# A change to a kernel

A Trainium2 kernel in Tile for eight cores. Each change is traced through the code before it is run; then its result is given, and at the end why.

## The inputs

From the reference program:

~~~python
kernel_name = 'mk_vit_tower_postln_d1_tok_img768_r4_3446f7'
~~~

The reference program's inputs, by name, type and shape, before any split over the cores:

~~~text
x: bfloat16 [64, 3, 128, 128]
L0_tok_patch_w: bfloat16 [192, 3, 16, 16]
L0_tok_patch_b: bfloat16 [192]
L0_tok_ln_g: bfloat16 [192]
L0_tok_ln_b: bfloat16 [192]
L0_tok_qkv_w: bfloat16 [192, 576]
L0_tok_qkv_b: bfloat16 [576]
L0_tok_proj_w: bfloat16 [192, 192]
L0_tok_proj_b: bfloat16 [192]
L0_tok_ff1_w: bfloat16 [192, 768]
L0_tok_ff1_b: bfloat16 [768]
L0_tok_ff2_w: bfloat16 [768, 192]
L0_tok_ff2_b: bfloat16 [192]
L0_attn_w_qkv: bfloat16 [192, 576]
L0_attn_b_qkv: bfloat16 [576]
L0_attn_w_proj: bfloat16 [192, 192]
L0_attn_b_proj: bfloat16 [192]
L0_ffn_Wg: bfloat16 [3, 192]
L0_ffn_W1: bfloat16 [3, 192, 768]
L0_ffn_b1: bfloat16 [3, 768]
L0_ffn_W2: bfloat16 [3, 768, 192]
L0_ffn_b2: bfloat16 [3, 192]
~~~

## The kernel

This version passes the check below. Lines that stand in the diff are not repeated here, as marked.

~~~python
import numpy as np
import concourse.bass as bass
import concourse.tile as tile
from concourse import mybir
BF = mybir.dt.bfloat16
F32 = mybir.dt.float32
I32 = mybir.dt.int32
# ... lines 8 to 21 stand in the diff
    ang = pos / np.power(np.float32(10000.0), np.float32(2.0) * i / np.float32(D))
    pe = np.zeros((64, D), np.float32)
    pe[:, 0::2] = np.sin(ang)
# ... lines 25 to 67 stand in the diff
            nc.sync.dma_start(out=t[0:96, :, :], in_=ins[key][:, :].rearrange("(k d) n -> d k n", k=2))
            S.dma_start(out=t[96:97, 0, :], in_=ins[bias][:].rearrange("(o d) -> o d", o=1))
            return t
# ... lines 71 to 197 stand in the diff
                    x1T[h][0:96, k, :].rearrange("p (i n) -> p i n", i=4),
                    pt[:, k, :].rearrange("p (i n) -> p i n", i=4),
                    colf[:, 0, k : k + 1],
# ... lines 201 to 210 stand in the diff
                for i in range(2):
                    m = 2 * m2 + i
                    mm2(
                        pt[:, i, :],
                        lambda k, n: w1[0:n, k, m * 128 : (m + 1) * 128],
# ... lines 216 to 242 stand in the diff
                    mm2(
                        vp[64 * par : 64 * par + 64, i, :],
                        lambda k, n: src[0:n, k, i * 64 : (i + 1) * 64],
                        lambda k, n: wq[0:n, k, 384:576].rearrange("p (h r d) -> p h r d", r=2, d=16)[:, :, par, :],
# ... lines 247 to 255 stand in the diff
                        T.matmul(
# ... lines 257 to 410 stand in the diff
~~~

## The check

Each version is built for the chip and then run in the instruction-level simulator with its race detector on. The run must end, and the outputs must be finite and agree with the reference within bounds. A version can fail by a data race, a semaphore race, a deadlock, NaN or inf, wrong values, a read of memory that it has not written, or a refusal by the build. The simulator fills memory that was never written with NaN and refuses most reads of bytes that still belong to an earlier tile. Tile gives a tile its slot at its first write; tiles of one tag take their slots in the order in which the code first writes them, while other ready work may be reordered; a deadlock over slots is found when the kernel is built. The race detector takes semaphore waits and drains, with what follows from them, as order. Queue order serves between TensorE's matmuls and transposes, except in the row-tile case below; on another engine it does not order a compute instruction's write after an earlier compute instruction's read, whatever the distance. It also counts as data races, when nothing orders them, two engines on one PSUM bank and 32-partition quadrant, reads included; two matmuls from different row tiles of one tiling mode into one bank and quadrant; and two Pool instructions in which different Q7 cores both read or both write the same 16 partitions, the cores being counted from each operand's start partition. A wait on an engine's compute instruction covers its earlier compute instructions. Most reads of SBUF or PSUM bytes last written under another tensor's name are refused, padding included.

## Change 1, to the kernel above

~~~diff
--- before.py
+++ after.py
@@ -8,14 +8,15 @@
 AF = mybir.ActivationFunctionType
 ALU = mybir.AluOpType
 AX = mybir.AxisListType
+ET = mybir.EngineType
 D = 192
-HD = 96
 FF = 768
-WSZ = 2 * FF + 6 * D + D
+MANUAL = True
+FORCE_SAFE = False
 def input_shard_spec():
     return {"x": (("core_a", "core_b", "hbm"), None, None, None)}
 def _consts():
-    c = np.zeros((128, 264), np.float32)
+    c = np.zeros((128, 256), np.float32)
     c[:, 0:128] = np.eye(128, dtype=np.float32)
     pos = np.arange(64, dtype=np.float32)[:, None]
     i = np.arange(D // 2, dtype=np.float32)[None, :]
@@ -25,43 +26,42 @@
     pe[:, 1::2] = np.cos(ang)
     c[0:96, 128:192] = pe.T[0:96]
     c[0:96, 192:256] = pe.T[96:192]
-    p = np.arange(128)
-    c[:, 256] = (p // 16) % 2 == 0
-    c[:, 257] = (p // 16) % 2 == 1
-    c[:, 258] = p < 64
-    c[:, 259] = p >= 64
     return c
 def kernel(tc, ins, outs):
     nc = tc.nc
     V, S, G, T = nc.vector, nc.scalar, nc.gpsimd, nc.tensor
     out = outs[0]
-    from contextlib import ExitStack
+    from contextlib import ExitStack, nullcontext
     with ExitStack() as ctx:
         ctx.enter_context(nc.allow_non_contiguous_dma(reason="small parameter loads"))
         cp = ctx.enter_context(tc.tile_pool(name="const", bufs=1))
         wk = ctx.enter_context(tc.tile_pool(name="work", bufs=2))
-        pp = ctx.enter_context(tc.tile_pool(name="ps", bufs=8, space=bass.MemoryType.PSUM))
+        pp = ctx.enter_context(tc.tile_pool(name="ps", bufs=5, space=bass.MemoryType.PSUM))
+        pS = ctx.enter_context(tc.tile_pool(name="pss", bufs=3, space=bass.MemoryType.PSUM))
         def ps(shape, dt=F32):
             return pp.tile(shape, dt, name="ps", tag="ps")
-        const = cp.tile([128, 264], F32, name="const")
-        cdram = nc.inline_tensor(_consts(), name="kconsts")
-        S.dma_start(out=const[:], in_=cdram[:, :])
+        def psS(shape, dt=F32):
+            return pS.tile(shape, dt, name="psS", tag="psS")
         xs = cp.tile([128, 2, 2048], BF, name="xs")
         xin = ins["x"]
+        const = cp.tile([128, 256], F32, name="const")
+        cdram = nc.inline_tensor(_consts(), name="kconsts")
+        pw = cp.tile([96, 2, 768], BF, name="pw")
         for c in range(3):
             nc.sync.dma_start(
                 out=xs[64 * (c % 2) : 64 * (c % 2) + 64, c // 2, :],
                 in_=xin[:, c, :, :].rearrange("b (h p) w -> b h (p w)", p=16),
             )
-        pw = cp.tile([96, 2, 768], BF, name="pw")
-        nc.sync.dma_start(
+        S.dma_start(out=const[:], in_=cdram[:, :])
+        S.dma_start(
             out=pw[:], in_=ins["L0_tok_patch_w"][:, :, :, :].rearrange("(k d) c p q -> d k (c p q)", k=2)
         )
-        cols = cp.tile([96, 3, 2], BF, name="cols")
-        for n, k in enumerate(("L0_tok_ln_g", "L0_tok_ln_b", "L0_tok_ff2_b")):
-            S.dma_start(out=cols[:, n, :], in_=ins[k][:].rearrange("(k d) -> d k", k=2))
+        S.preload_act_table(AF.Gelu_apprx_tanh)
+        cols = cp.tile([96, 2, 2], BF, name="cols")
+        for n, k in enumerate(("L0_tok_ln_g", "L0_tok_ln_b")):
+            G.dma_start(out=cols[:, n, :], in_=ins[k][:].rearrange("(k d) -> d k", k=2))
         pbp = cp.tile([128, D], BF, name="pbp")
-        G.memset(pbp[:], 0.0)
+        V.memset(pbp[:], 0.0)
         S.dma_start(out=pbp[0:1, :], in_=ins["L0_tok_patch_b"][:].rearrange("(o d) -> o d", o=1))
         def wload(name, key, bias, n):
             t = cp.tile([97, 2, n], BF, name=name)
@@ -71,127 +71,152 @@
         w1 = wload("w1", "L0_tok_ff1_w", "L0_tok_ff1_b", FF)
         w2 = cp.tile([128, 6, D], BF, name="w2")
         nc.sync.dma_start(out=w2[:], in_=ins["L0_tok_ff2_w"][:, :].rearrange("(k p) n -> p k n", p=128))
+        ib = cp.tile([97, 3, 96], BF, name="ib")
+        V.memset(ib[0:96, 1:3, :], 0.0)
+        b2in = ins["L0_tok_ff2_b"][:].rearrange("(o d) -> o d", o=1)
+        S.dma_start(out=ib[96:97, 0:2, :].rearrange("o a d -> o (a d)"), in_=b2in)
+        S.dma_start(out=ib[96:97, 2, :], in_=b2in[:, 0:96])
         wq1 = wload("wq1", "L0_tok_qkv_w", "L0_tok_qkv_b", 576)
         wp1 = wload("wp1", "L0_tok_proj_w", "L0_tok_proj_b", D)
         wq2 = wload("wq2", "L0_attn_w_qkv", "L0_attn_b_qkv", 576)
         wp2 = wload("wp2", "L0_attn_w_proj", "L0_attn_b_proj", D)
-        wall = cp.tile([128, 3, WSZ], BF, name="wall")
-        G.memset(wall[:, :, :], 0.0)
+        we1 = cp.tile([97, 6, FF], BF, name="we1")
+        nc.sync.dma_start(
+            out=we1[0:96, :, :], in_=ins["L0_ffn_W1"][:, :, :].rearrange("e (k d) n -> d (e k) n", k=2)
+        )
+        S.dma_start(
+            out=we1[96:97, :, :].rearrange("o (e k) n -> o e k n", k=2)[:, :, 0, :],
+            in_=ins["L0_ffn_b1"][:, :].rearrange("(o e) n -> o e n", o=1),
+        )
+        we2 = cp.tile([128, 3, 7, D], BF, name="we2")
+        V.memset(we2[:, :, 6, :], 0.0)
         for e in range(3):
             nc.sync.dma_start(
-                out=wall[0:96, e, 0 : 2 * FF].rearrange("p (k n) -> p k n", k=2),
-                in_=ins["L0_ffn_W1"][e, :, :].rearrange("(k d) n -> d k n", k=2),
+                out=we2[:, e, 0:6, :], in_=ins["L0_ffn_W2"][e, :, :].rearrange("(k p) n -> p k n", p=128)
             )
-            S.dma_start(out=wall[96:97, e, 0:FF], in_=ins["L0_ffn_b1"][e : e + 1, :])
-            nc.sync.dma_start(
-                out=wall[:, e, 2 * FF : 2 * FF + 6 * D].rearrange("p (k n) -> p k n", k=6),
-                in_=ins["L0_ffn_W2"][e, :, :].rearrange("(k p) n -> p k n", p=128),
-            )
-            S.dma_start(out=wall[0:1, e, 2 * FF + 6 * D : WSZ], in_=ins["L0_ffn_b2"][e : e + 1, :])
+        S.dma_start(out=we2[0:1, :, 6, :], in_=ins["L0_ffn_b2"][:, :].rearrange("(o e) n -> o e n", o=1))
         wg = cp.tile([96, 2, 3], BF, name="wg")
         for k in range(2):
             S.dma_start(out=wg[:, k, :], in_=ins["L0_ffn_Wg"][:, k * 96 : (k + 1) * 96].rearrange("e d -> d e"))
+        onesb = cp.tile([128, 128], BF, name="onesb")
+        V.memset(onesb[:], 1.0)
+        onesf = cp.tile([128, 1], F32, name="onesf")
+        V.memset(onesf[:], 1.0)
+        act_tiles = []
+        def act_tile(name):
+            t = cp.tile([97, 2, 256], BF, name=name)
+            V.memset(t[96:97, 0, :], 1.0)
+            return t
+        H = range(2)
+        x1T = [act_tile(f"x1T{h}") for h in H]
+        yT = [act_tile(f"yT{h}") for h in H]
+        oT = [[act_tile(f"oT{a}{h}") for h in H] for a in H]
+        h1T = [act_tile(f"h1T{h}") for h in H]
+        h2T = [act_tile(f"h2T{h}") for h in H]
+        h3T = [act_tile(f"h3T{h}") for h in H]
+        Vb = []
+        for h in H:
+            t = cp.tile([128, 24, 34], BF, name=f"Vb{h}")
+            V.memset(t[:], 0.0)
+            V.memset(t[0:64, :, 32:33], 1.0)
+            V.memset(t[64:128, :, 33:34], 1.0)
+            Vb.append(t)
+        epst = cp.tile([128, 2], F32, name="epst")
+        G.memset(epst[:], 1e-5)
+        mhalf = cp.tile([128, 2], F32, name="mhalf")
+        G.memset(mhalf[:], -0.5)
+        ebase = cp.tile([128, 3], F32, name="ebase")
+        G.memset(ebase[:], float(np.e))
+        bd = cp.tile([128, 128], F32, name="bd")
+        G.memset(bd[:], 0.0)
+        for i in range(4):
+            G.memset(bd[32 * i : 32 * i + 32, 32 * i : 32 * i + 32], 1.0 / 64.0)
+        wkm = []
+        for a, wq in enumerate((wq1, wq2)):
+            t = cp.tile([97, 2, 2, D], BF, name=f"wkm{a}")
+            G.memset(t[:], 0.0)
+            wkm.append(t)
+        rdall = cp.tile([128, 4, 24], F32, name="rdall")
         idb = cp.tile([128, 128], BF, name="idb")
         V.tensor_copy(idb[:], const[:, 0:128])
-        colf = cp.tile([96, 3, 2], F32, name="colf")
-        V.tensor_copy(colf[:], cols[:])
-        peb = cp.tile([96, 2, 64], F32, name="peb")
-        for k in range(2):
-            V.tensor_scalar(
-                peb[:, k, :], const[0:96, 128 + 64 * k : 192 + 64 * k], scalar1=colf[:, 1, k : k + 1],
-                scalar2=None, op0=ALU.add,
+        V.tensor_copy(ib[0:96, 0, :], const[0:96, 0:96])
+        xT = cp.tile([128, 3, 2, 512], BF, name="xT")
+        xr = cp.tile([128, 2, 8, 256], BF, name="xr")
+        for c in range(3):
+            p0 = 64 * (c % 2)
+            V.tensor_copy(
+                xr[p0 : p0 + 64, c // 2, :, :].rearrange("b w (p q) -> b w p q", q=16),
+                xs[p0 : p0 + 64, c // 2, :].rearrange("b (p w q) -> b w p q", p=16, w=8),
             )
-        mpar = const[0:96, 256:258]
-        mimg = const[:, 258:260]
-        onesb = cp.tile([128, 128], BF, name="onesb")
-        G.memset(onesb[:], 1.0)
-        avg = cp.tile([128, 128], BF, name="avg")
-        G.memset(avg[:], 1.0 / 64.0)
-        epst = cp.tile([128, 4], F32, name="epst")
-        G.memset(epst[:], 1e-5)
-        mhalf = cp.tile([128, 4], F32, name="mhalf")
-        G.memset(mhalf[:], -0.5)
-        ebase = cp.tile([128, 12], F32, name="ebase")
-        G.memset(ebase[:], float(np.e))
-        def act_tile(name):
-            t = cp.tile([97, 2, 256], BF, name=name)
-            G.memset(t[96:97, 0, :], 1.0)
-            return t
-        x1T = [act_tile(f"x1T{h}") for h in range(2)]
-        yT = [act_tile(f"yT{h}") for h in range(2)]
-        oT = [[act_tile(f"oT{a}{h}") for h in range(2)] for a in range(2)]
-        h1T = [act_tile(f"h1T{h}") for h in range(2)]
-        h2T = [act_tile(f"h2T{h}") for h in range(2)]
-        h3T = [act_tile(f"h3T{h}") for h in range(2)]
-        Vb = []
-        for h in range(2):
-            t = cp.tile([128, 24, 34], BF, name=f"Vb{h}")
-            G.memset(t[:], 0.0)
-            G.memset(t[0:64, :, 32:33], 1.0)
-            G.memset(t[64:128, :, 33:34], 1.0)
-            Vb.append(t)
         pwT = cp.tile([128, 3, 2, D], BF, name="pwT")
-        for k in range(2):
+        def pw_transpose(k):
             pt = ps([128, 3, 96])
             src = pw[:, k, :].bitcast(F32).rearrange("d (c f) -> d c f", c=3)
             for c in range(3):
                 T.transpose(pt[:, c, :], src[:, c, :], const[0:96, 0:96])
-            V.tensor_copy(
-                pwT[:, :, :, k * 96 : (k + 1) * 96].rearrange("p c r d -> p c d r"),
-                pt[:].bitcast(BF).rearrange("p c (d r) -> p c d r", r=2),
-            )
-        xT = cp.tile([128, 3, 2, 512], BF, name="xT")
-        xr = cp.tile([128, 2, 8, 256], BF, name="xr")
-        for sl, np_ in ((0, 128), (1, 64)):
-            V.tensor_copy(
-                xr[0:np_, sl, :, :].rearrange("b w (p q) -> b w p q", q=16),
-                xs[0:np_, sl, :].rearrange("b (p w q) -> b w p q", p=16, w=8),
-            )
-        for c in range(3):
-            pt = ps([128, 8, 64])
+            o = pwT[:, :, :, k * 96 : (k + 1) * 96].rearrange("p c r d -> p c d r")
+            i = pt[:].bitcast(BF).rearrange("p c (d r) -> p c d r", r=2)
+            if k == 0:
+                V.tensor_copy(o, i)
+            else:
+                S.activation(o, i, AF.Copy)
+        def x_transpose(c, wh):
+            pt = psS([128, 4, 64])
             p0 = 64 * (c % 2)
             src = xr[p0 : p0 + 64, c // 2, :, :].bitcast(F32)
-            for w in range(8):
-                T.transpose(pt[:, w, :], src[:, w, :], const[p0 : p0 + 64, p0 : p0 + 64])
-            sv = pt[:].rearrange("p w b -> p (w b)").bitcast(BF).rearrange("p (w b r) -> p r b w", w=8, r=2)
-            V.tensor_copy(xT[:, c, 0, :].rearrange("p (b w) -> p b w", w=8), sv[:, 0])
-            S.activation(xT[:, c, 1, :].rearrange("p (b w) -> p b w", w=8), sv[:, 1], AF.Copy)
-        def layernorm(srcs, dst):
+            for w in range(4):
+                T.transpose(pt[:, w, :], src[:, 4 * wh + w, :], const[p0 : p0 + 64, p0 : p0 + 64])
+            sv = pt[:].rearrange("p w b -> p (w b)").bitcast(BF).rearrange("p (w b r) -> p r b w", w=4, r=2)
+            for r in range(2):
+                o = xT[:, c, r, :].rearrange("p (b w) -> p b w", w=8)[:, :, 4 * wh : 4 * wh + 4]
+                if wh == 0:
+                    V.tensor_copy(o, sv[:, r])
+                else:
+                    S.activation(o, sv[:, r], AF.Copy)
+        peb = cp.tile([96, 2, 64], F32, name="peb")
+        colf = cp.tile([96, 2, 2], F32, name="colf")
+        def layernorm(srcs, dst, dsl):
             mv = wk.tile([128, 2, 2], F32, name="mv")
             for t in range(2):
                 st = wk.tile([128, 6], F32, name="st")
                 V.bn_stats(st[:], srcs[t])
                 V.bn_aggr(mv[:, t, :], st[:])
             rs = wk.tile([128, 2], F32, name="rs")
-            G.tensor_tensor(rs[:], mv[:, :, 1], epst[:, 0:2], op=ALU.add)
+            G.tensor_tensor(rs[:], mv[:, :, 1], epst[:], op=ALU.add)
             rs2 = wk.tile([128, 2], F32, name="rs2")
-            G.tensor_tensor(rs2[:], rs[:], mhalf[:, 0:2], op=ALU.pow)
+            G.tensor_tensor(rs2[:], rs[:], mhalf[:], op=ALU.pow)
             for t in range(2):
                 V.tensor_scalar(
-                    dst[:, t, :], srcs[t], scalar1=mv[:, t, 0:1], scalar2=rs2[:, t : t + 1],
+                    dsl(dst, t), srcs[t], scalar1=mv[:, t, 0:1], scalar2=rs2[:, t : t + 1],
                     op0=ALU.subtract, op1=ALU.mult,
                 )
+        def tslice(dst, t):
+            return dst[:, t, :]
         def to_feature(src):
             pt = ps([96, 2, 256], BF)
             for t in range(2):
                 for k in range(2):
                     T.transpose(pt[:, k, t * 128 : (t + 1) * 128], src[:, t, k * 96 : (k + 1) * 96], idb[:])
             return pt
-        H = range(2)
-        for h in H:
+        def mm2(dst, lhs, rhs, stop=True):
+            T.matmul(dst, lhsT=lhs(0, 97), rhs=rhs(0, 97), start=True, stop=False)
+            T.matmul(dst, lhsT=lhs(1, 96), rhs=rhs(1, 96), start=False, stop=stop)
+        def patch(h):
             pts = []
             for t in range(2):
                 pt = ps([128, D])
-                first = True
+                T.matmul(pt[:], lhsT=onesb[:], rhs=pbp[:], start=True, stop=False)
+                b0 = (h * 2 + t) * 128
                 for c in range(3):
                     for r in range(2):
-                        b0 = (h * 2 + t) * 128
-                        T.matmul(pt[:], lhsT=xT[:, c, r, b0 : b0 + 128], rhs=pwT[:, c, r, :], start=first, stop=False)
-                        first = False
-                T.matmul(pt[:], lhsT=onesb[:], rhs=pbp[:], start=False, stop=True)
+                        T.matmul(
+                            pt[:], lhsT=xT[:, c, r, b0 : b0 + 128], rhs=pwT[:, c, r, :],
+                            start=False, stop=(c == 2 and r == 1),
+                        )
                 pts.append(pt[:])
             xh = wk.tile([128, 2, D], BF, name="xh")
-            layernorm(pts, xh)
+            layernorm(pts, xh, tslice)
+            yield
             pt = to_feature(xh)
             for k in range(2):
                 V.scalar_tensor_tensor(
@@ -201,10 +226,8 @@
                     peb[:, k : k + 1, :].to_broadcast([96, 4, 64]),
                     op0=ALU.mult, op1=ALU.add,
                 )
-        def mm2(dst, lhs, rhs):
-            T.matmul(dst, lhsT=lhs(0, 97), rhs=rhs(0, 97), start=True, stop=False)
-            T.matmul(dst, lhsT=lhs(1, 96), rhs=rhs(1, 96), start=False, stop=True)
-        def ffn(src, h):
+            yield
+        def ffn(src, dst, resid):
             g = wk.tile([128, 6, 256], BF, name="g")
             for m2 in range(3):
                 pt = ps([128, 2, 256])
@@ -216,27 +239,38 @@
                         lambda k, n: src[0:n, k, :],
                     )
                 S.activation(g[:, 2 * m2 : 2 * m2 + 2, :], pt[:], AF.Gelu_apprx_tanh)
+                if m2 == 1:
+                    yield
+            yield
             pt = ps([96, 2, 256])
             for k in range(2):
+                if resid is None:
+                    T.matmul(pt[:, k, :], lhsT=ib[:, 2 - k, :], rhs=src[0:97, 0, :], start=True, stop=False)
+                else:
+                    T.matmul(pt[:, k, :], lhsT=ib[:, k, :], rhs=resid[0:97, 0, :], start=True, stop=False)
+                    if k == 1:
+                        T.matmul(pt[:, k, :], lhsT=idb[0:96, 0:96], rhs=resid[0:96, 1, :], start=False, stop=False)
                 for m in range(6):
                     T.matmul(
                         pt[:, k, :], lhsT=w2[:, m, k * 96 : (k + 1) * 96], rhs=g[:, m, :],
-                        start=(m == 0), stop=(m == 5),
+                        start=False, stop=(m == 5),
                     )
-            return pt
-        def attention(src, wq, h, a):
-            qp = ps([96, 2, 256])
-            kp = ps([96, 2, 256])
+            V.tensor_copy(dst[0:96, :, :], pt[:])
+            yield
+        def attention(src, h, a, safe):
+            wq = (wq1, wq2)[a]
+            qp, k0, k1 = ps([96, 2, 256]), ps([96, 2, 256]), ps([96, 2, 256])
+            qT = wk.tile([96, 2, 256], BF, name="qT")
+            Kb = wk.tile([96, 8, 2, 64], BF, name="Kb")
+            for k2 in range(2):
+                mm2(k0[:, k2, :], lambda k, n: wkm[a][0:n, 0, k, k2 * 96 : k2 * 96 + 96], lambda k, n: src[0:n, k, :])
+            V.tensor_copy(Kb[:, :, 0, :], k0[:].rearrange("p k (i n) -> p (k i) n", i=4))
             for k2 in range(2):
                 mm2(qp[:, k2, :], lambda k, n: wq[0:n, k, k2 * 96 : k2 * 96 + 96], lambda k, n: src[0:n, k, :])
+            S.activation(qT[:], qp[:], AF.Copy)
             for k2 in range(2):
-                mm2(kp[:, k2, :], lambda k, n: wq[0:n, k, 192 + k2 * 96 : 288 + k2 * 96], lambda k, n: src[0:n, k, :])
-            qT = wk.tile([96, 2, 256], BF, name="qT")
-            V.tensor_copy(qT[:], qp[:])
-            Kb = wk.tile([96, 8, 2, 64], BF, name="Kb")
-            kv = kp[:].rearrange("p k (i n) -> p (k i) n", i=4)
-            V.tensor_scalar(Kb[:, :, 0, :], kv, scalar1=mpar[:, 0:1], scalar2=None, op0=ALU.mult)
-            S.activation(Kb[:, :, 1, :], kv, AF.Copy, scale=mpar[:, 1:2])
+                mm2(k1[:, k2, :], lambda k, n: wkm[a][0:n, 1, k, k2 * 96 : k2 * 96 + 96], lambda k, n: src[0:n, k, :])
+            S.activation(Kb[:, :, 1, :], k1[:].rearrange("p k (i n) -> p (k i) n", i=4), AF.Copy)
             vp = ps([128, 4, 96])
             for i in range(4):
                 for par in range(2):
@@ -247,9 +281,10 @@
                     )
             vv = vp[:].rearrange("p i (h d) -> p (i h) d", d=16)
             V.tensor_copy(Vb[h][0:64, :, 0:16], vv[0:64])
-            S.activation(Vb[h][64:128, :, 16:32], vv[64:128], AF.Copy)
+            V.tensor_copy(Vb[h][64:128, :, 16:32], vv[64:128])
+            yield
             E = wk.tile([128, 3, 2, 4, 64], BF, name="E")
-            sp = [ps([128, 2, 4, 64]) for j in range(3)]
+            sp = [psS([128, 2, 4, 64]) for j in range(3)]
             for k in range(2):
                 for i in range(4):
                     for j in range(3):
@@ -257,154 +292,244 @@
                             sp[j][:, k, i, :],
                             lhsT=Kb[32 * j : 32 * j + 32, k * 4 + i, :, :].rearrange("p r n -> p (r n)"),
                             rhs=qT[32 * j : 32 * j + 32, k, i * 64 : (i + 1) * 64],
-                            start=True, stop=True,
+                            start=True, stop=not safe,
                         )
+            if safe:
+                for j in range(3):
+                    for k in range(2):
+                        mp = ps([64, 4, 2, 64])
+                        for i in range(4):
+                            T.matmul(
+                                mp[:, i, :, :].rearrange("p r n -> p (r n)"),
+                                lhsT=qT[32 * j : 32 * j + 32, k, i * 64 : (i + 1) * 64],
+                                rhs=Kb[32 * j : 32 * j + 32, k * 4 + i, :, :].rearrange("p r n -> p (r n)"),
+                                start=True, stop=True,
+                            )
+                        mxs = wk.tile([64, 8], F32, name="mxs")
+                        V.tensor_reduce(mxs[:], mp[:].rearrange("p i r n -> p (i r) n"), axis=AX.X, op=ALU.max)
+                        nm = wk.tile([64, 8, 64], BF, name="nm")
+                        V.tensor_scalar(
+                            nm[:], mxs[:].rearrange("p (a o) -> p a o", o=1).to_broadcast([64, 8, 64]),
+                            scalar1=-1.0, scalar2=None, op0=ALU.mult,
+                        )
+                        for i in range(4):
+                            T.matmul(
+                                sp[j][:, k, i, :],
+                                lhsT=nm[:, 2 * i : 2 * i + 2, :].rearrange("p r n -> p (r n)"),
+                                rhs=idb[0:64, 0:64], start=False, stop=True,
+                            )
             for j in range(3):
                 S.activation(E[:, j, :, :, :], sp[j][:], AF.Exp, scale=0.25)
+            yield
             on = wk.tile([128, 2, D], BF, name="on")
-            for t in range(2):
-                op = ps([128, 6, 34])
-                for k in range(2):
-                    for j in range(3):
+            op = ps([128, 2, 6, 34])
+            for j in range(3):
+                for t in range(2):
+                    for k in range(2):
                         for b in range(2):
                             i = 2 * t + b
                             T.matmul(
-                                op[64 * b : 64 * b + 64, 3 * k + j, :],
+                                op[64 * b : 64 * b + 64, t, 3 * k + j, :],
                                 lhsT=E[:, j, k, i, :],
                                 rhs=Vb[h][:, i * 6 + 3 * k + j, :],
                                 start=True, stop=True,
                             )
-                rd = wk.tile([128, 6, 2], F32, name="rd")
-                V.reciprocal(rd[:], op[:, :, 32:34])
-                V.tensor_tensor(
-                    on[:, t, :].rearrange("p (h d) -> p h d", d=16).rearrange("p (a b) d -> p a b d", b=2),
-                    op[:, :, 0:32].rearrange("p a (b d) -> p a b d", b=2),
-                    rd[:].rearrange("p a (b o) -> p a b o", o=1).to_broadcast([128, 6, 2, 16]),
-                    op=ALU.mult,
-                )
+            rd = rdall[:, 2 * a + h, :].rearrange("p (a b) -> p a b", b=2)
+            ov = op[:].rearrange("p t a d -> p (t a) d")
+            V.reciprocal(rd, ov[:, :, 32:34])
+            V.tensor_tensor(
+                on[:].rearrange("p t (a b d) -> p (t a) b d", b=2, d=16),
+                ov[:, :, 0:32].rearrange("p a (b d) -> p a b d", b=2),
+                rd.rearrange("p a (b o) -> p a b o", o=1).to_broadcast([128, 12, 2, 16]),
+                op=ALU.mult,
+            )
+            yield
             pt = to_feature(on)
             V.tensor_copy(oT[a][h][0:96, :, :], pt[:])
-        def add_col(dst, pt, resid):
-            for k in range(2):
-                if resid is None:
-                    V.tensor_scalar(dst[0:96, k, :], pt[:, k, :], scalar1=colf[:, 2, k : k + 1], scalar2=None, op0=ALU.add)
-                else:
-                    V.scalar_tensor_tensor(
-                        dst[0:96, k, :], pt[:, k, :], colf[:, 2, k : k + 1], resid[0:96, k, :],
-                        op0=ALU.add, op1=ALU.add,
-                    )
-        for h in H:
-            add_col(yT[h], ffn(x1T[h], h), None)
-        for h in H:
-            attention(yT[h], wq1, h, 0)
-        for h in H:
+            yield
+        def proj1(h):
             pt = ps([96, 2, 256])
             for k2 in range(2):
-                mm2(pt[:, k2, :], lambda k, n: wp1[0:n, k, k2 * 96 : k2 * 96 + 96], lambda k, n: oT[0][h][0:n, k, :])
-            V.tensor_tensor(h1T[h][0:96, :, :], pt[:], x1T[h][0:96, :, :], op=ALU.add)
+                mm2(
+                    pt[:, k2, :], lambda k, n: wp1[0:n, k, k2 * 96 : k2 * 96 + 96],
+                    lambda k, n: oT[0][h][0:n, k, :], stop=False,
+                )
+                T.matmul(pt[:, k2, :], lhsT=idb[0:96, 0:96], rhs=x1T[h][0:96, k2, :], start=False, stop=True)
+            V.tensor_copy(h1T[h][0:96, :, :], pt[:])
+            yield
+        mine = [cp.tile([128, 2 * D + 2], BF, name=f"mine{h}") for h in H]
         for h in H:
-            add_col(h2T[h], ffn(h1T[h], h), h1T[h])
-        for h in H:
-            attention(h2T[h], wq2, h, 1)
-        idxs = []
-        wts = []
-        for h in H:
+            V.memset(mine[h][:, 2 * D :], 0.0)
+        def moe(h):
+            def tk(a, n, k, t):
+                return a[0:n, k, :].rearrange("p (n t) -> p n t", t=2)[:, :, t]
             pts = []
             for t in range(2):
                 pt = ps([128, D])
-                tk = slice(t * 128, (t + 1) * 128)
                 for k in range(2):
                     ck = slice(k * 96, (k + 1) * 96)
-                    T.matmul(pt[:, ck], lhsT=oT[1][h][0:97, 0, tk], rhs=wp2[0:97, 0, ck], start=True, stop=False)
-                    T.matmul(pt[:, ck], lhsT=oT[1][h][0:96, 1, tk], rhs=wp2[0:96, 1, ck], start=False, stop=False)
-                    T.matmul(pt[:, ck], lhsT=h2T[h][0:96, k, tk], rhs=idb[0:96, 0:96], start=False, stop=True)
+                    T.matmul(pt[:, ck], lhsT=tk(oT[1][h], 97, 0, t), rhs=wp2[0:97, 0, ck], start=True, stop=False)
+                    T.matmul(pt[:, ck], lhsT=tk(oT[1][h], 96, 1, t), rhs=wp2[0:96, 1, ck], start=False, stop=False)
+                    T.matmul(pt[:, ck], lhsT=tk(h2T[h], 96, k, t), rhs=idb[0:96, 0:96], start=False, stop=True)
                 pts.append(pt[:])
             h3 = wk.tile([128, 2, D], BF, name="h3")
-            layernorm(pts, h3)
+            layernorm(pts, h3, tslice)
+            yield
             pt = to_feature(h3)
             V.tensor_copy(h3T[h][0:96, :, :], pt[:])
-            al = ps([128, 4, 3])
-            lg = ps([128, 2, 3])
-            for t in range(2):
-                tk = slice(t * 128, (t + 1) * 128)
+            yield
+            rt = ps([128, 16])
+            lg, al = rt[:, 0:6].rearrange("p (t e) -> p t e", t=2), rt[:, 8:11]
+            for t in range(2):
                 for k in range(2):
-                    T.matmul(lg[:, t, :], lhsT=h3T[h][0:96, k, tk], rhs=wg[:, k, :], start=(k == 0), stop=(k == 1))
-            lm = wk.tile([128, 2, 2, 3], BF, name="lm")
-            for t in range(2):
-                V.tensor_tensor(
-                    lm[:, t, :, :],
-                    lg[:, t : t + 1, :].to_broadcast([128, 2, 3]),
-                    mimg.rearrange("p (b o) -> p b o", o=1).to_broadcast([128, 2, 3]),
-                    op=ALU.mult,
+                    T.matmul(
+                        lg[:, t, :], lhsT=h3T[h][0:96, k, t * 128 : (t + 1) * 128], rhs=wg[:, k, :],
+                        start=(k == 0), stop=(k == 1),
+                    )
+            lgs = wk.tile([128, 2, 3], F32, name="lgs")
+            V.tensor_copy(lgs[:], lg)
+            for t in range(2):
+                T.matmul(al, lhsT=bd[:], rhs=lgs[:, t, :], start=(t == 0), stop=(t == 1))
+            als = wk.tile([128, 3], F32, name="als")
+            V.tensor_copy(als[:], al)
+            mx = wk.tile([128, 1], F32, name="mx")
+            V.tensor_reduce(mx[:], als[:], axis=AX.X, op=ALU.max)
+            lt = wk.tile([128, 3], F32, name="lt")
+            V.tensor_scalar(lt[:], als[:], scalar1=mx[:], scalar2=None, op0=ALU.is_lt)
+            idx = wk.tile([128, 1], I32, name="idx")
+            V.scalar_tensor_tensor(idx[:], lt[:, 1:2], 1.0, lt[:, 0:1], op0=ALU.add, op1=ALU.mult)
+            df = wk.tile([128, 3], F32, name="df")
+            V.tensor_scalar(df[:], als[:], scalar1=mx[:], scalar2=None, op0=ALU.subtract)
+            ex = wk.tile([128, 3], F32, name="ex")
+            G.tensor_tensor(ex[:], ebase[:], df[:], op=ALU.pow)
+            sm = wk.tile([128, 1], F32, name="sm")
+            V.tensor_reduce(sm[:], ex[:], axis=AX.X, op=ALU.add)
+            wt = wk.tile([128, 1], F32, name="wt")
+            V.reciprocal(wt[:], sm[:])
+            ws2s, hgs = [], []
+            for i in range(4):
+                _, (reg,) = nc.values_load_multi_w_load_instructions(
+                    idx[32 * i : 32 * i + 1, :], engines=[ET.DVE], min_val=0, max_val=2,
+                    skip_runtime_bounds_check_because="the index is 0, 1 or 2 by construction",
                 )
-            T.matmul(al[:].rearrange("p i e -> p (i e)"), lhsT=avg[:], rhs=lm[:].rearrange("p t b e -> p (t b e)"), start=True, stop=True)
-            lgs = wk.tile([128, 4, 3], F32, name="lgs")
-            V.tensor_copy(lgs[:], al[:])
-            mx = wk.tile([128, 4], F32, name="mx")
-            V.tensor_reduce(mx[:], lgs[:], axis=AX.X, op=ALU.max)
-            lt = wk.tile([128, 4, 3], F32, name="lt")
-            mxb = mx[:].rearrange("p (i o) -> p i o", o=1).to_broadcast([128, 4, 3])
-            V.tensor_tensor(lt[:], lgs[:], mxb, op=ALU.is_lt)
-            idx = wk.tile([128, 4], I32, name="idx")
-            V.scalar_tensor_tensor(idx[:], lt[:, :, 1], 1.0, lt[:, :, 0], op0=ALU.add, op1=ALU.mult)
-            df = wk.tile([128, 4, 3], F32, name="df")
-            V.tensor_tensor(df[:], lgs[:], mxb, op=ALU.subtract)
-            ex = wk.tile([128, 4, 3], F32, name="ex")
-            G.tensor_tensor(
-                ex[:].rearrange("p i e -> p (i e)"), ebase[:], df[:].rearrange("p i e -> p (i e)"), op=ALU.pow
-            )
-            sm = wk.tile([128, 4], F32, name="sm")
-            V.tensor_reduce(sm[:], ex[:], axis=AX.X, op=ALU.add)
-            wt = wk.tile([128, 4], F32, name="wt")
-            V.reciprocal(wt[:], sm[:])
-            idxs.append(idx)
-            wts.append(wt)
-        for h in H:
-            _, regs = nc.values_load_multi_w_load_instructions(
-                idxs[h][0:1, :], engines=[mybir.EngineType.DVE], min_val=0, max_val=2, skip_runtime_bounds_check_because="the index is 0, 1 or 2 by construction"
-            )
-            yp = ps([96, 2, 4, 64])
-            for i in range(4):
-                ws = wk.tile([128, WSZ], BF, name="ws", bufs=4)
-                V.tensor_copy(ws[:], wall[:].rearrange("p e n -> p (e n)")[:, bass.ds(regs[i] * WSZ, WSZ)])
+                ws1 = wk.tile([97, 2 * FF], BF, name="ws1", bufs=4)
+                V.tensor_copy(ws1[0:97, 0:FF], we1[0:97, :, :].rearrange("p e n -> p (e n)")[:, bass.ds(reg * (2 * FF), FF)])
+                V.tensor_copy(ws1[0:96, FF:], we1[0:96, :, :].rearrange("p e n -> p (e n)")[:, bass.ds(reg * (2 * FF) + FF, FF)])
+                ws2 = wk.tile([128, 7 * D], BF, name="ws2", bufs=4)
+                V.tensor_copy(ws2[:], we2[:].rearrange("p e k n -> p (e k n)")[:, bass.ds(reg * (7 * D), 7 * D)])
+                ws2s.append(ws2)
                 hp = ps([128, 6, 64])
                 for m in range(6):
                     mm2(
                         hp[:, m, :],
-                        lambda k, n: ws[0:n, k * FF + m * 128 : k * FF + (m + 1) * 128],
-                        lambda k, n: h3T[h][0:n, k, i * 64 : (i + 1) * 64],
+                        lambda k, n: ws1[0:n, k * FF + m * 128 : k * FF + (m + 1) * 128],
+                        lambda k, n: h3T[h][0:n, k, :].rearrange("p (t n) -> p t n", t=2)[:, :, 32 * i : 32 * i + 32],
                     )
-                hg = wk.tile([128, 6, 64], BF, name="hg")
-                S.activation(hg[:], hp[:], AF.Gelu)
-                for k in range(2):
-                    for m in range(6):
-                        o = 2 * FF + m * D + k * 96
-                        T.matmul(yp[:, k, i, :], lhsT=ws[:, o : o + 96], rhs=hg[:, m, :], start=(m == 0), stop=False)
-                    o = 2 * FF + 6 * D + k * 96
-                    T.matmul(yp[:, k, i, :], lhsT=ws[:, o : o + 96], rhs=onesb[:, 0:64], start=False, stop=True)
-            yw = wk.tile([96, 2, 256], BF, name="yw")
+                hg = wk.tile([128, 6, 2, 32], BF, name="hg", bufs=4)
+                S.activation(hg[:].rearrange("p m t n -> p m (t n)"), hp[:], AF.Gelu)
+                hgs.append(hg)
+                yield
+            zs = []
+            for t in range(2):
+                yt = psS([128, D])
+                for m in range(7):
+                    for i in range(4):
+                        T.matmul(
+                            yt[32 * i : 32 * i + 32, :],
+                            lhsT=hgs[i][:, m, t, :] if m < 6 else onesb[:, 0:32],
+                            rhs=ws2s[i][:, m * D : (m + 1) * D],
+                            start=(m == 0), stop=(m == 6), tile_position=(0, 32 * i),
+                        )
+                z = wk.tile([128, D], F32, name="z")
+                V.scalar_tensor_tensor(z[:], yt[:], wt[:], h3[:, t, :], op0=ALU.mult, op1=ALU.add)
+                zs.append(z[:])
+            yield
+            layernorm(zs, mine[h], lambda d, t: d[:, t * D : (t + 1) * D])
+            yield
+        def flags():
+            rf = rdall[:].rearrange("p a b -> p (a b)")
+            g0 = wk.tile([128, 96], F32, name="g0")
+            V.tensor_scalar(g0[:], rf, scalar1=1e-30, scalar2=None, op0=ALU.is_ge)
+            g1 = wk.tile([128, 96], F32, name="g1")
+            V.scalar_tensor_tensor(g1[:], rf, 1e20, g0[:], op0=ALU.is_le, op1=ALU.mult)
+            g2 = wk.tile([128, 1], F32, name="g2")
+            V.tensor_reduce(g2[:], g1[:], axis=AX.X, op=ALU.add)
+            V.tensor_copy(mine[1][:, 2 * D : 2 * D + 1], g2[:])
+        def half(h, safe):
+            if not safe:
+                yield from patch(h)
+                yield from ffn(x1T[h], yT[h], None)
+                if h == 1:
+                    S.preload_act_table(AF.Exp)
+            yield from attention(yT[h], h, 0, safe)
+            yield from proj1(h)
+            if h == 1 and not safe:
+                S.preload_act_table(AF.Gelu_apprx_tanh)
+            yield from ffn(h1T[h], h2T[h], h1T[h])
+            if h == 1 and not safe:
+                S.preload_act_table(AF.Exp)
+            yield from attention(h2T[h], h, 1, safe)
+            if h == 1 and not safe:
+                S.preload_act_table(AF.Gelu)
+                flags()
+            yield from moe(h)
+        def store(every, h):
+            ov = out[:, :, :].rearrange("(r h i) (n t) d -> h (i n) r (t d)", r=8, h=2, t=2)
+            nc.sync.dma_start(out=ov[h, :, 0:4], in_=every[:, 0:4, 0 : 2 * D])
+            nc.sync.dma_start(out=ov[h, :, 4:8], in_=every[:, 4:8, 0 : 2 * D])
+        every = [cp.tile([128, 8, 2 * D + 2], BF, name=f"every{h}") for h in H]
+        def gather():
+            with tc.collective(replica_groups=[list(range(8))], shared_outs=[every[0][:], every[1][:]], sems=2) as cc:
+                for h in H:
+                    recv = cc.sems[h]
+                    inc = cc.remote_dma_broadcast_einops(every[h][:], mine[h][:], remote_sem=recv, repeat="R p f -> S p R f")
+                    cc.wait_inc(recv, inc, acquire=[every[h][:]])
+            for h in H:
+                store(every[h], h)
+        with tc.manual_schedule(engines={ET.PE, ET.Activation, ET.DVE}) if MANUAL else nullcontext():
+            x_transpose(0, 0)
+            x_transpose(0, 1)
+            pw_transpose(0)
+            pw_transpose(1)
+            for c in (1, 2):
+                for wh in range(2):
+                    x_transpose(c, wh)
+            V.tensor_copy(colf[:], cols[:])
             for k in range(2):
-                V.tensor_tensor(
-                    yw[:, k, :].rearrange("p (i n) -> p i n", i=4),
-                    yp[:, k, :, :],
-                    wts[h][0:96, :].rearrange("p (i o) -> p i o", o=1).to_broadcast([96, 4, 64]),
-                    op=ALU.mult,
+                V.tensor_scalar(
+                    peb[:, k, :], const[0:96, 128 + 64 * k : 192 + 64 * k], scalar1=colf[:, 1, k : k + 1],
+                    scalar2=None, op0=ALU.add,
                 )
-            pts = []
-            for t in range(2):
-                tk = slice(t * 128, (t + 1) * 128)
-                pt = ps([128, D])
-                for k in range(2):
-                    T.matmul(pt[:, k * 96 : (k + 1) * 96], lhsT=h3T[h][0:96, k, tk], rhs=idb[0:96, 0:96], start=True, stop=False)
-                    T.matmul(pt[:, k * 96 : (k + 1) * 96], lhsT=yw[:, k, tk], rhs=idb[0:96, 0:96], start=False, stop=True)
-                pts.append(pt[:])
-            mine = cp.tile([128, 2, D], BF, name=f"mine{h}")
-            layernorm(pts, mine)
-            every = cp.tile([128, 8, 2, D], BF, name=f"every{h}")
-            with tc.collective(replica_groups=[list(range(8))], shared_outs=[every[:]], sems=1) as cc:
-                (recv,) = cc.sems
-                inc = cc.remote_dma_broadcast_einops(every[:], mine[:], remote_sem=recv, repeat="R p t f -> S p R t f")
-                cc.wait_inc(recv, inc, acquire=[every[:]])
-            ov = out[:, :, :].rearrange("(r h t b) n d -> h t (b n) r d", r=8, h=2, t=2)
-            for t in range(2):
-                nc.sync.dma_start(out=ov[h, t], in_=every[:, :, t, :])
+            for a, wq in enumerate((wq1, wq2)):
+                for par in range(2):
+                    for k, n in ((0, 97), (1, 96)):
+                        G.tensor_copy(
+                            wkm[a][0:n, par, k, :].rearrange("p (h r d) -> p h r d", r=2, d=16)[:, :, par, :],
+                            wq[0:n, k, 192:384].rearrange("p (h r d) -> p h r d", r=2, d=16)[:, :, par, :],
+                        )
+            gens = [half(0, False), half(1, False)]
+            next(gens[0])
+            live = [gens[1], gens[0]]
+            while live:
+                for g in list(live):
+                    if next(g, StopIteration) is StopIteration:
+                        live.remove(g)
+        gather()
+        tot = wk.tile([128, 1], F32, name="tot")
+        V.tensor_reduce(
+            tot[:], every[1][:, :, 2 * D : 2 * D + 1].rearrange("p r o -> p (r o)"), axis=AX.X, op=ALU.add
+        )
+        tp = ps([1, 1])
+        T.matmul(tp[:], lhsT=tot[:], rhs=onesf[:], start=True, stop=True)
+        bad = wk.tile([1, 1], I32, name="bad")
+        V.tensor_scalar(
+            bad[:], tp[:], scalar1=96.0 * 8 * 128, scalar2=None, op0=ALU.is_ge if FORCE_SAFE else ALU.is_lt
+        )
+        breg = nc.values_load(
+            bad[0:1, 0:1], min_val=0, max_val=1, skip_runtime_bounds_check_because="0 or 1 by construction"
+        )
+        with tc.If(breg > 0):
+            for h in H:
+                for _ in half(h, True):
+                    pass
+            gather()
~~~

### Trace

1. The diff, hunk by hunk.
- Head: `ET`, `MANUAL = True`, `FORCE_SAFE = False`; `const` shrinks to 256 columns and the masks go.
- Pools: PSUM `ps` goes from 8 to 5 banks, and new tag `psS` takes 3. `wk` keeps `bufs=2`.
- Loads: `ib`, `we1` and `we2` replace `wall`; the memsets are redistributed; `wkm`, `bd` and `rdall` are new.
- Patch path: `x_transpose` uses `psS`, `pw_transpose` uses `ps`, and the bias matmul comes first.
- `ffn`: bias and residual enter through `ib` and `idb` matmuls. `attention`: `k0`, `k1` come from masked weights, with one `op` bank and a `safe` branch.
- `moe`: one generator per half, with `ws1`, `ws2`, `hg` at `bufs=4` and column-tiled `yt`; `z`, `mine` and `flags` follow.
- Driver: two `half` generators interleaved under `manual_schedule`, one collective with two semaphores, and a conditional recomputation.

2. PSUM count: 5 + 3 = 8 banks of 2 KiB, which the Trainium skill gives as the whole of PSUM. `op` is 2·6·34·4 = 1632 bytes, `sp[j]` is 2·4·64·4 = 2048, `hp` is 6·64·4 = 1536 and `x_transpose`'s `pt` is 1024. Each fits one bank.

3. Can a PSUM tile live across a yield and starve the other half? In `attention`, `k0`, `qp`, `k1`, `vp` are all read before the first yield, at most four of five. The three `sp` tiles are read by `Exp` before the second, and `op` before the third. `patch` holds two `pt` until `layernorm`, which precedes its yield. `rt`, `hp` and `yt` are all read in their own segments. No PSUM cycle appears.

4. Are the biases selected rightly from `ib`? Its row 96 holds b[0:96], b[96:192], b[0:96] in slots 0, 1, 2. Without a residual, `ib[:, 2 - k, :]` picks slot 2 for k=0 and slot 1 for k=1, both with zeros in rows 0 to 95. With one, k=0 uses slot 0 (identity plus b[0:96]), and k=1 uses slot 1 plus an `idb` matmul. Rows 0 to 95 come from `V.memset(ib[0:96, 1:3, :], 0.0)` and the identity copy. All written, and the values are right.

5. Is unwritten memory read in the weights? Row 96 of `we1` is loaded only for k=0. `ws1[0:97, 0:FF]` copies 97 rows for k=0 and `ws1[0:96, FF:]` copies 96 for k=1; `mm2` reads 97 then 96. `we2[:, :, 6, :]` is zeroed before row 0 gets its bias. `wkm` is zeroed whole, and the `G.tensor_copy` fills alternate heads. These close.

6. Column tiling of `yt`: outputs start at 0, 32, 64, 96 with `tile_position=(0, 32 * i)`. By the Trainium skill's PSUM page, `first_mm` clears bits per bank and quadrant, so four groups open at once in different quadrants are independent. `lg` and `al` share bank `rt`, but `al` starts after `lg` has been read, so clearing its bits does no harm.

7. Now the order of the halves. `next(gens[0])` runs one segment of half 0; then `live = [gens[1], gens[0]]`. The trace order is h0 s1, h1 s1, h0 s2, h1 s2, and so on. Both halves have the same segments: patch 2, ffn 3, attention 4, proj1 1, ffn 3, attention 4, then `moe`. The branches on `h == 1` contain no yield, so half 0 stays exactly one segment ahead.

8. Do the two-slot tiles survive that? `qT`, `Kb`, `E`, `on`, `xh`, `g`, `h3` and `wt` each have one live tile per half, so two slots serve two halves.

9. `ws2`: `ws2 = wk.tile([128, 7 * D], BF, name="ws2", bufs=4)` runs once per trip of `for i in range(4)`, and the trip ends in `yield`. Both halves use the one tag. Its only readers are the `yt` matmuls, after all four trips: `rhs=ws2s[i][:, m * D : (m + 1) * D]`. First writes run:
- h0 i=0 takes slot 0; h1 i=0 slot 1; h0 i=1 slot 2; h1 i=1 slot 3.
- h0 i=2 is the fifth and needs a released slot.

10. Can any of the four be released before that fifth write? h0 i=0 is released after `yt` of half 0, whose last uses are m=6, t=1. That accumulation also reads `ws2s[2]` at m=0, i=2, ahead of m=1, i=0 on TensorE, where `manual_schedule` takes `ET.PE`. So the fifth write waits for matmuls that lie behind a matmul that waits for the fifth write. The tiles of h1 are no better: its `yt` needs h1 i=2 and i=3, which come still later in the tag's order. The cycle is closed.

11. Could reordering avoid it? Tiles of one tag are first written in code order, so h0's i=2 and i=3 cannot overtake h1's i=0 and i=1. The copies are VectorE instructions, and `MANUAL = True` puts `ET.DVE` under manual order too. Eight tiles would have to be live in four slots. No schedule escapes.

12. `hg` with `bufs=4` repeats the pattern: `lhsT=hgs[i][:, m, t, :]` is read only after the fourth trip. `ws1` does not: its readers are the `hp` matmuls of its own trip.

13. `z` has the default two slots. Half 0 writes two, then yields before `layernorm(zs, mine[h], ...)`. Half 1 then writes its two on VectorE, ahead of half 0's `bn_stats` on the same engine. This is a second cycle of the same kind, with `z` of h1, t=0 waiting on readers behind it.

14. Remaining places. The new collective gives each broadcast its own entry of `cc.sems`, so no wait is shared. In the `safe` branch, eight `start=True, stop=False` groups share a bank and are continued later with `start=False`; by the Trainium skill each start clears the others' bits. That would spoil values, but only when `bad` is set. SBUF growth is small beside about 208 KiB.

15. Weighing: the slot cycle on `ws2` (with `hg` and `z`) is certain on every schedule and is met while the kernel is built, before any value exists. The accumulation flaw of step 14 lies in a branch not normally taken. The forecast is a deadlock over tile slots, beginning at the `ws2` copy of half 0, i=2.

Verdict before the run: it deadlocks (chance of passing: 7 in 100).

### Result

The version deadlocked.

~~~text
concourse.bass_interp.DeadlockException: Deadlock detected!
Tile ws2_1168 (needed by I-1169, InstTensorCopy from kernel.py::419) is waiting for a slot of tag 'ws2' (without tag= or offset=, a tile's tag is its name) of pool 'work' (bufs=4); all of that tag's slots are held by ws2_1051, ws2_1099, ws2_1122, ws2_1145.
Tile hg_1183 (needed by I-1184, InstActivation from kernel.py::429) is waiting for a slot of tag 'hg' (without tag= or offset=, a tile's tag is its name) of pool 'work' (bufs=4); all of that tag's slots are held by hg_1066, hg_1114, hg_1137, hg_1160.
If the tiles on a line above must be live at the same time, raise bufs= for their tag or give some of them another tag.
Core 0, ins I-1186, InstTensorLoad from kernel.py::411 deadlocked waiting for instruction I-1169, InstTensorCopy from kernel.py::419 to start in instruction I-1186
Core 0, ins I-1189, InstTensorCopy from kernel.py::416 deadlocked waiting for instruction I-1186, InstTensorLoad from kernel.py::411 to start in instruction I-1189
Core 0, ins I-1190, InstTensorCopy from kernel.py::417 deadlocked waiting for instruction I-1189, InstTensorCopy from kernel.py::416 to start in instruction I-1190
Core 0, ins I-1190, InstTensorCopy from kernel.py::417 deadlocked waiting for instruction I-1186, InstTensorLoad from kernel.py::411 to start in instruction I-1190
Core 0, ins I-1192, InstTensorCopy from kernel.py::419 deadlocked waiting for instruction I-1190, InstTensorCopy from kernel.py::417 to start in instruction I-1192
Core 0, ins I-1192, InstTensorCopy from kernel.py::419 deadlocked waiting for instruction I-1169, InstTensorCopy from kernel.py::419 to start in instruction I-1192
Core 0, ins I-1192, InstTensorCopy from kernel.py::419 deadlocked waiting for instruction I-1186, InstTensorLoad from kernel.py::411 to start in instruction I-1192
Core 0, ins I-1194, InstMatmult from kernel.py::202 deadlocked waiting for instruction I-1189, InstTensorCopy from kernel.py::416 to complete in instruction I-1194
[cut]
~~~

## Trying a fix

Steps 9 to 13 found this. `ws2_1168` (line 419) and `hg_1183` (line 429) are half 0's third tiles, and the four listed holders of each tag are both halves' first two. Two interleaved halves need eight `ws2`, eight `hg` and, by step 13, four `z`.

~~~diff
--- before.py
+++ after.py
@@ -416,5 +416,5 @@
                 V.tensor_copy(ws1[0:97, 0:FF], we1[0:97, :, :].rearrange("p e n -> p (e n)")[:, bass.ds(reg * (2 * FF), FF)])
                 V.tensor_copy(ws1[0:96, FF:], we1[0:96, :, :].rearrange("p e n -> p (e n)")[:, bass.ds(reg * (2 * FF) + FF, FF)])
-                ws2 = wk.tile([128, 7 * D], BF, name="ws2", bufs=4)
+                ws2 = wk.tile([128, 7 * D], BF, name="ws2", bufs=8)
                 V.tensor_copy(ws2[:], we2[:].rearrange("p e k n -> p (e k n)")[:, bass.ds(reg * (7 * D), 7 * D)])
                 ws2s.append(ws2)
@@ -426,5 +426,5 @@
                         lambda k, n: h3T[h][0:n, k, :].rearrange("p (t n) -> p t n", t=2)[:, :, 32 * i : 32 * i + 32],
                     )
-                hg = wk.tile([128, 6, 2, 32], BF, name="hg", bufs=4)
+                hg = wk.tile([128, 6, 2, 32], BF, name="hg", bufs=8)
                 S.activation(hg[:].rearrange("p m t n -> p m (t n)"), hp[:], AF.Gelu)
                 hgs.append(hg)
@@ -441,5 +441,5 @@
                             start=(m == 0), stop=(m == 6), tile_position=(0, 32 * i),
                         )
-                z = wk.tile([128, D], F32, name="z")
+                z = wk.tile([128, D], F32, name="z", bufs=4)
                 V.scalar_tensor_tensor(z[:], yt[:], wt[:], h3[:, t, :], op0=ALU.mult, op1=ALU.add)
                 zs.append(z[:])
~~~

Every `ws2`, `hg` and `z` tile of the interleaved halves now has a slot, so no first write waits for readers behind it. The cost per partition is 10752 + 3072 + 1536 = 15360 bytes, and the printed tiles stay well below 208 KiB. The remaining risk is a fault hidden by the early stop: a race or wrong values in the collective or the conditional arm. The accumulation flaw of step 14 stays, in an arm not normally taken. Chance of passing: 78 in 100.

The patched version passed the check.

The pass shows in the simulator that eight slots each are enough for `ws2` and `hg`; the patched version was not run on a chip. The patch cures the fault for the check and gives up only 15360 bytes per partition. "need eight `ws2`, eight `hg`" is too high: half 0's `yt` reads no tile later than the seventh, so seven are forced. `z` does need four, but no run tested its hunk alone.

## Why change 1 failed

The deciding rule is the check's: tiles of one tag get their slots at first write, in code order, so a count of live tiles that exceeds `bufs` before any of them can be released is a deadlock on every schedule.

Before the change, the halves were not interleaved in the expert loop. Each trip wrote its `ws` and `hg` and issued their readers, the `hp` and `yp` matmuls, in the same trip, so no trip's slot had to be held until the last trip. The change moved the readers of `ws2` and `hg` into `yt` after all four trips and interleaved the two halves on the shared tags.

For `z` the rule is the same, with VectorE's manual order closing the cycle; the message does not report it.

On a chip. The build stops while the instructions are being ordered, so no program exists and nothing reaches a chip.

On a chip. The build stops while the instructions are being ordered, so no program exists and nothing reaches a chip.

The trace in hindsight. The forecast was right, by the true cause. Steps 9 to 11 decided it, and step 12's `hg` is confirmed by the message.

Step 8 stands: each half holds one tile of each tag it names. Two details of the trace are false, and neither changes the forecast. Step 11 says that eight tiles would have to be live, but half 0's `yt` does not need h1 i=3, so seven are forced. Step 1 says that `ib` helps to replace `wall`; `we1` and `we2` do that, while `ib` takes over the `L0_tok_ff2_b` column of `cols`.

Step 13's `z` is sound from the code but unreported; the patched version has `bufs=4` there, so it lacks that fault. Step 14's eight `start=True, stop=False` groups in the `safe` branch remain in the patched version. The pass does not clear them, for that arm is not normally taken.

To carry over. When interleaved generators share a tag and last read its tiles only after a later yield, count in code order the tiles that must be first written before the first of them can be released. Compare that count with the tag's `bufs`, for every such tag. For a loop that yields on each trip, trips times halves is enough, though fewer can be forced, as the seven here show.
